# A change to a kernel

A Trainium2 kernel in Tile. Each change is traced through the code before it is run; then its result is given, and at the end why.

## The inputs

From the reference program:

~~~python
kernel_name = 'mk_cond_resid_d4_seqx_r4_9c0c0f'
~~~

The reference program's inputs, by name, type and shape:

~~~text
x: float32 [32, 64, 512]
itok_B_1_198: int32 [32]
itok_B_0_3: int32 [32]
itok_B_0_6: int32 [32]
itok_Bx257_0_4111: int32 [32, 257]
itok_B_37_3939: int32 [32]
L0_cond_weights: float32 [200, 64, 64]
L1_cond_W_base: float32 [512, 512]
L1_cond_Wt: float32 [512, 512]
L1_cond_A: float32 [4, 16, 512]
L1_cond_B_w: float32 [4, 512, 16]
L1_cond_Wp: float32 [512, 512]
L1_cond_scaling: float32 [4]
L2_cond_W: float32 [512, 512]
L2_cond_A: float32 [8, 16, 512]
L2_cond_Bm: float32 [8, 512, 16]
L2_cond_scalings: float32 [8]
L3_cond_Wq: float32 [512, 512]
L3_cond_Wk: float32 [256, 512]
L3_cond_Wv: float32 [256, 512]
L3_cond_Wo: float32 [512, 512]
L3_cond_q_norm_scale: float32 [64]
L3_cond_k_norm_scale: float32 [64]
L3_cond_k_blocks: float32 [4112, 4, 16, 64]
L3_cond_v_blocks: float32 [4112, 4, 16, 64]
~~~

## The kernel

This version passes the check below. Parts that the changes do not touch are left out, as marked.

~~~python
from contextlib import ExitStack
import concourse.bass as bass
import concourse.tile as tile
from concourse import mybir
from concourse._compat import with_exitstack
from concourse.masks import make_identity
F32 = mybir.dt.float32
I32 = mybir.dt.int32
AF = mybir.ActivationFunctionType
ALU = mybir.AluOpType
AX = mybir.AxisListType
PSUM = bass.MemoryType.PSUM
DRAM = bass.MemoryType.DRAM
B, T, D = 32, 64, 512
P = 128
NT = B * T // P
NC = D // P
H, G, HD = 8, 4, 64
BLOCK, NBLK, WINDOW = 16, 257, 256
WBLK = 21
WPOS = WBLK * BLOCK
KC = WPOS // 3
ENT = 5
E1, R1, E2, R2 = 4, 16, 8, 16
KV1, KVB = 3, 8
SCALE = 256.0**-0.5
EPS = 1e-6
BIG = 1e30
ROUND = 12582912.0
TWO_PI = 6.283185307179586
PI_1, PI_2, PI_3 = 6.28125, 0.0019350051879882812, 3.0199159819567e-07
PI_MAX = 3.1415925
@with_exitstack
def cond_resid_kernel(
    ctx: ExitStack,
    tc: tile.TileContext,
    x: bass.AP,
# ... lines 38 to 57 left out
    kns: bass.AP,
    cache: bass.AP,
    invf: bass.AP,
    out: bass.AP,
):
    nc = tc.nc
    ctx.enter_context(
        tc.manual_schedule(
            engines={mybir.EngineType.PE, mybir.EngineType.Pool, mybir.EngineType.SP}
# ... lines 67 to 72 left out
    const = ctx.enter_context(tc.tile_pool(name="const", bufs=1))
    wts = ctx.enter_context(tc.tile_pool(name="wts", bufs=1))
    keep = ctx.enter_context(tc.tile_pool(name="keep", bufs=1))
    dram = ctx.enter_context(tc.tile_pool(name="dram", bufs=1, space=DRAM))
    phase = ExitStack()
    lin = phase.enter_context(tc.tile_pool(name="lin", bufs=1))
    xs = phase.enter_context(tc.tile_pool(name="xs", bufs=2))
    ps_stack = ExitStack()
    ps_mm = ps_stack.enter_context(tc.tile_pool(name="ps_mm", bufs=8, space=PSUM))
    def far_side(stack, name, bufs):
        pool = tc.tile_pool(name=name, bufs=bufs, side="right", reuse_waits="tile")
        return stack.enter_context(pool)
    kvp = far_side(ctx, "kvp", KV1)
    newkv = dram.tile([B * T, 2 * G * HD], F32, name="newkv")
    windows = {b: dram.tile([KC, 6 * G * HD], F32, name=f"window{b}") for b in range(KV1, B)}
    ranked = dram.tile([E1 * R1 + E2 * R2, D], F32, name="ranked")
    def bank(name):
        return ps_mm.tile([P, 512], F32, tag="mm", name=name)
    cond_i = const.tile([P, B], I32, name="cond_i")
    kv_i = const.tile([P, B], I32, name="kv_i")
    kvq_i = const.tile([P, 1], I32, name="kvq_i")
    N1 = E1 * R1
    NG, GT = 4, 512
    PER = GT // P
    w0g = [lin.tile([P, PER, HD], F32, name=f"w0g{n}") for n in range(NG)]
    wds = [lin.tile([P, PER, P], F32, name=f"wd{n}") for n in range(2)]
    wq_s = wts.tile([P, NC, D], F32, name="wq_s")
    wkv_s = wts.tile([P, NC, D], F32, tag="kvo", name="wkv_s")
    prep_stack = ExitStack()
    prep = prep_stack.enter_context(tc.tile_pool(name="prep", bufs=1))
    NF = HD // 2
    ang = prep.tile([P, NT, NF], F32, name="ang")
    turns = prep.tile([P, NT * NF], F32, name="turns")
    red = prep.tile([P, NT * NF], F32, name="red")
    wbT_s = prep.tile([P, NC, D], F32, name="wbT_s")
    wb_s = prep.tile([P, NC, D], F32, name="wb_s")
    w2_s = prep.tile([P, NC, D], F32, name="w2_s")
    a2_s = prep.tile([P, NC, P], F32, name="a2_s")
    a1_s = prep.tile([P, NC, 2, N1], F32, name="a1_s")
    wt_s = prep.tile([P, NC, D], F32, name="wt_s")
    b1_s = prep.tile([P, NC, N1], F32, name="b1_s")
    wp_s = prep.tile([P, NC, D], F32, name="wp_s")
    iv = prep.tile([P, HD // 2], F32, name="iv")
    tab_i = prep.tile([P, NBLK], I32, name="tab_i")
    x0s = {}
    def load_rows(t, src, eng):
        eng.dma_start(t, src.rearrange("(c p) n -> p c n", p=P))
    def load_x(i):
        x0s[i] = xs.tile([P, D], F32, tag="x0", name=f"x0_{i}", bufs=6)
        nc.sync.dma_start(x0s[i], x[i * P : (i + 1) * P, :])
    part_i = const.tile([P, 1], I32, name="part_i")
    nc.gpsimd.iota(part_i, [[0, 1]], base=0, channel_multiplier=1)
    def part(op, by, name):
        ti = const.tile([P, 1], I32, name=name + "_i")
        nc.vector.tensor_scalar(ti, part_i, by, None, op0=op)
        tf = const.tile([P, 1], F32, name=name)
        nc.vector.tensor_copy(tf, ti)
        return tf
    t_p = part(ALU.bitwise_and, T - 1, "t_p")
    off_p = part(ALU.bitwise_and, BLOCK - 1, "off_p")
    e_p = part(ALU.logical_shift_right, 4, "e_p")
    q_p = part(ALU.logical_shift_right, 5, "q_p")
    eps_t = const.tile([P, 1], F32, name="eps_t")
    nc.vector.memset(eps_t, EPS * HD)
    seen = const.tile([P, 1], F32, name="seen")
    for c in range(NC):
        eng = nc.scalar if c % 2 else nc.sync
        eng.dma_start(wbT_s[:, c, :], wbT[c * P : (c + 1) * P, :])
    nc.sync.dma_start(cond_i, cond.partition_broadcast(P))
    nc.scalar.copy(seen, eps_t)
    for c in range(NC):
        nc.sync.dma_start(w2_s[:, c, :], w2T[c * P : (c + 1) * P, :])
    for q in range(4):
        nc.sync.dma_start(kvq_i[q * B : (q + 1) * B, :], kvlen.unsqueeze(1))
# ... lines 147 to 152 left out
    load_rows(a2_s, a2T, nc.sync)
    nc.sync.dma_start(iv, invf.partition_broadcast(P))
    adapters = []
    for name, idx, scal, ne in (("m_l1", idx1, scal1, E1), ("m_l2", idx2, scal2, E2)):
        ii = prep.tile([P, B], I32, name=name + "_i")
        nc.sync.dma_start(ii, idx.partition_broadcast(P))
        sb = prep.tile([P, ne], F32, name=name + "_s")
        nc.sync.dma_start(sb, scal.partition_broadcast(P))
        adapters.append((name, ne, ii, sb))
    for i in range(4):
        load_x(i)
    ident = const.tile([P, P], F32, name="ident")
    make_identity(nc, ident)
    for wd in wds:
        nc.gpsimd.memset(wd, 0.0)
    ones = const.tile([P, P], F32, name="ones")
    nc.vector.memset(ones, 1.0)
    cond_f = const.tile([P, B], F32, name="cond_f")
    nc.vector.tensor_copy(cond_f, cond_i)
    wrow = const.tile([P, NT], I32, name="wrow")
    for h in range(2):
        rows = slice(h * T, (h + 1) * T)
        mine = cond_f.rearrange("p (i h) -> p h i", h=2)[rows, h, :]
        nc.vector.tensor_scalar(
            wrow[rows, :], mine, float(T), t_p[rows, :], op0=ALU.mult, op1=ALU.add
        )
    def keep_given(w, c):
        diag = w[:, c, c * P : (c + 1) * P]
        nc.vector.tensor_tensor(diag, diag, ident, op=ALU.add)
    def product_T(f, w, name):
        pt = bank(name)
        for k in range(NC):
            nc.tensor.matmul(pt, lhsT=f(k), rhs=w[:, k, :], start=k == 0, stop=k == NC - 1)
        return pt
    for c in range(NC):
        keep_given(wbT_s, c)
    turned_w = [bank(f"pw_{k}") for k in range(NC)]
    for n in range(24):
        nc.tensor.transpose(turned_w[n % NC][:, :P], ident, ident)
    for ic in range(NC):
        for k in range(NC):
            nc.tensor.transpose(
                turned_w[k][:, ic * P : (ic + 1) * P], wbT_s[:, ic, k * P : (k + 1) * P], ident
            )
    for k in range(NC):
        copy = nc.scalar.copy if k % 2 else nc.vector.tensor_copy
        copy(wb_s[:, k, :], turned_w[k])
        keep_given(w2_s, k)
    def gather_w0(j):
        for n in range(PER):
            i = j * PER + n
            nc.gpsimd.indirect_dma_start(
                out=w0g[j][:, n, :],
                out_offset=None,
                in_=w0,
                in_offset=bass.IndirectOffsetOnAxis(ap=wrow[:, i : i + 1], axis=0),
            )
    WQ = WBLK // 3
    def iota_f(shape, pattern, base, mult, name, pool=prep):
        t = pool.tile(shape, F32, name=name)
        nc.gpsimd.iota(
            t, pattern, base=base, channel_multiplier=mult, allow_small_or_imprecise_dtypes=True
        )
        return t
    dist = iota_f([P, WPOS], [[-1, WPOS]], 0, 0, "dist", const)
    io_e = iota_f([P, R1], [[1, R1]], 0, 0, "io_e")
    io_slot = iota_f([P, NBLK], [[1, NBLK]], 0, 0, "io_slot")
    io_w = iota_f([P, WQ], [[1, WQ]], -WQ, 0, "io_w")
    ent_t = iota_f([KC, B, ENT], [[0, B], [BLOCK, ENT]], 0, 0, "ent_t")
    ent_base = iota_f([KC, B, ENT], [[T, B], [0, ENT]], 1, 0, "ent_base")
    sel = prep.tile([WQ, KC], F32, name="sel")
    nc.gpsimd.memset(sel, 1.0)
    nc.gpsimd.affine_select(
        sel, sel, [[1, KC]], ALU.is_ge, 0.0, base=0, channel_multiplier=-BLOCK
    )
    nc.gpsimd.affine_select(
        sel, sel, [[-1, KC]], ALU.is_ge, 0.0, base=BLOCK - 1, channel_multiplier=BLOCK
    )
    for j in range(2):
        gather_w0(j)
    for i in range(4, 6):
        load_x(i)
    nc.sync.dma_start(ranked[N1:, :], b2)
    def blocks_of(ki, n, name):
        p1 = const.tile([n, ki.shape[1]], I32, name=name + "_p1")
        nc.vector.tensor_scalar(p1, ki, 1, None, op0=ALU.add)
        nc.vector.tensor_scalar(p1, p1, 4, None, op0=ALU.arith_shift_right)
        ws = const.tile([n, ki.shape[1]], F32, name=name + "_ws")
        nc.vector.tensor_scalar(ws, p1, -float(BLOCK), 0.0, op0=ALU.add, op1=ALU.max)
        nc.vector.tensor_scalar(ws, ws, float(NBLK - WBLK), None, op0=ALU.min)
        s0i = const.tile([n, ki.shape[1]], I32, name=name + "_s0i")
        nc.vector.tensor_scalar(s0i, ki, 4, None, op0=ALU.arith_shift_right)
        s0 = const.tile([n, ki.shape[1]], F32, name=name + "_s0")
        nc.vector.tensor_copy(s0, s0i)
        return ws, s0
    wsc, s0c = blocks_of(kvq_i, P, "col")
    tab_f = prep.tile([P, NBLK], F32, name="tab_f")
    nc.vector.tensor_copy(tab_f, tab_i)
    first_q = const.tile([P, 1], F32, name="first_q")
    nc.vector.tensor_scalar(first_q, q_p, 0.0, None, op0=ALU.is_equal)
    origin = const.tile([P, 1], F32, name="origin")
    nc.vector.scalar_tensor_tensor(origin, s0c, float(WQ), wsc, op0=ALU.add, op1=ALU.subtract)
    nc.vector.scalar_tensor_tensor(origin, origin, first_q, wsc, op0=ALU.mult, op1=ALU.add)
    nc.vector.scalar_tensor_tensor(origin, q_p, float(WQ), origin, op0=ALU.mult, op1=ALU.add)
    want = prep.tile([P, WQ], F32, name="want")
    nc.vector.tensor_scalar(want, io_w, origin, None, op0=ALU.add)
    win = prep.tile([P, WQ], F32, name="win")
    hit = prep.tile([P, NBLK], F32, name="hit")
    for w in range(WQ):
        nc.vector.scalar_tensor_tensor(
            hit,
# ... lines 264 to 271 left out
    kv_f = const.tile([P, B], F32, name="kv_f")
    nc.vector.tensor_copy(kv_f, kv_i)
    pos = const.tile([P, NT], F32, name="pos")
    for h in range(2):
        rows = slice(h * T, (h + 1) * T)
        mine = kv_f.rearrange("p (i h) -> p h i", h=2)[rows, h, :]
        nc.vector.tensor_scalar(pos[rows, :], mine, t_p[rows, :], None, op0=ALU.add)
    nc.vector.tensor_scalar(dist, dist, t_p, None, op0=ALU.add)
    ws, s0 = blocks_of(kv_i, P, "row")
    kvmod = const.tile([P, B], F32, name="kvmod")
    nc.vector.scalar_tensor_tensor(kvmod, s0, -float(BLOCK), kv_f, op0=ALU.mult, op1=ALU.add)
    ncent = const.tile([P, B], F32, name="ncent")
    nc.vector.scalar_tensor_tensor(ncent, ws, -float(BLOCK), kv_f, op0=ALU.mult, op1=ALU.add)
    nc.vector.tensor_scalar(ncent, ncent, -(WINDOW - 1) / 2.0, None, op0=ALU.add)
    mm_s = lin.tile([P, NC, D], F32, name="mm_s")
    SETS, Q = B // 4, 4
    a_sel = lin.tile([P, NC, B, 2, R1], F32, name="a_sel")
    b_sel = {}
    m2T = prep.tile([P, D], F32, name="m2T")
    c12T = prep.tile([P, P], F32, name="c12T")
    p1 = prep.tile([N1, D], F32, name="p1")
    pbT = prep.tile([P, NC, N1], F32, name="pbT")
    nc.vector.memset(c12T, 0.0)
    winT = prep.tile([WQ, P], F32, name="winT")
    entd = prep.tile([B, B, ENT], F32, name="entd")
    def turn_win():
        pw = bank("pw")
        nc.tensor.transpose(pw[:WQ, :P], win, ident)
        nc.vector.tensor_copy(winT, pw[:WQ, :P])
        nc.vector.tensor_tensor(
            entd,
            ident[:B, :B].unsqueeze(2).to_broadcast([B, B, ENT]),
            win[:B, :ENT].unsqueeze(1).to_broadcast([B, B, ENT]),
            op=ALU.mult,
        )
    blk = const.tile([KC, 3 * B], F32, name="blk")
    old_row = const.tile([KC, 3 * B], I32, name="old_row")
    ent_blk = const.tile([KC, B * ENT], F32, name="ent_blk")
    def block_numbers():
        pb = bank("pb")
        nc.tensor.matmul(pb[:KC, : 3 * B], lhsT=sel, rhs=winT[:, B:], start=True, stop=True)
        nc.tensor.matmul(
            pb[:KC, 3 * B : 3 * B + B * ENT],
            lhsT=ones[:B, :KC],
            rhs=entd.rearrange("b c j -> b (c j)"),
            start=True,
            stop=True,
        )
        nc.vector.tensor_copy(blk, pb[:KC, : 3 * B])
        nc.vector.tensor_scalar(
            old_row, blk, float(BLOCK), off_p[:KC, :], op0=ALU.mult, op1=ALU.add
        )
        nc.vector.tensor_copy(ent_blk, pb[:KC, 3 * B : 3 * B + B * ENT])
    pms = [bank(f"pm_{ic}") for ic in range(NC)]
    for at in range(NC * NC):
        k, ic = divmod(at, NC)
        if at == 11:
            turn_win()
        if at == 14:
            block_numbers()
        nc.tensor.matmul(
            pms[ic],
            lhsT=wb_s[:, k, ic * P : (ic + 1) * P],
            rhs=w2_s[:, k, :],
            start=k == 0,
            stop=k == NC - 1,
        )
    for ic in range(NC):
        nc.scalar.copy(mm_s[:, ic, :], pms[ic])
    kvts, fetched = {}, []
    def gather_old(b):
        t = kvp.tile([KC, 3, 2 * G * HD], F32, tag="kvt", name=f"old_{b}")
        rows = const.tile([KC, 3], I32, name=f"at_{b}")
        nc.vector.tensor_copy(rows, old_row.rearrange("k (c b) -> k b c", c=3)[:, b, :])
        for c in range(3):
            nc.gpsimd.indirect_dma_start(
                out=t[:, c, :],
                out_offset=None,
                in_=cache,
                in_offset=bass.IndirectOffsetOnAxis(ap=rows[:, c : c + 1], axis=0),
            )
        for last in fetched:
            nc.sync.dma_start(windows[last], kvts[last].rearrange("k c n -> k (c n)"))
        fetched[:] = [b] if b >= KV1 else []
        kvts[b] = t
    old = list(range(B))[::-1]
    def gather_some(n):
        for _ in range(n):
            if old:
                gather_old(old.pop(0))
    gather_some(1)
    def product_64(f, w, dst, name):
        pt = bank(name)
        for k in (0, 2, 1, 3):
            h = k // 2 * N1
            nc.tensor.matmul(
                pt[h : h + N1, :], lhsT=f[:, k, :], rhs=w[:, k, :], start=k % 2 == 0, stop=k % 2 == 1
            )
        other = prep.tile([N1, D], F32, name=name + "_b")
        nc.scalar.copy(other, pt[N1:, :])
        return lambda: nc.vector.tensor_tensor(dst, pt[:N1, :], other, op=ALU.add)
    same_r = const.tile([P, R1], F32, name="same_r")
    nc.vector.tensor_scalar(same_r, io_e, off_p, None, op0=ALU.is_equal)
    at_i = const.tile([P, 1], I32, name="at_i")
    nc.vector.tensor_scalar(
        at_i, part_i, 4, E1 - 1, op0=ALU.logical_shift_right, op1=ALU.bitwise_and
    )
    e1_p = const.tile([P, 1], F32, name="e1_p")
    nc.vector.tensor_copy(e1_p, at_i)
    masks, index_f = [], []
    for (name, ne, ii, sb), ep in zip(adapters, (e1_p, e_p)):
        fi = prep.tile([P, B], F32, name=name + "_f")
        nc.vector.tensor_copy(fi, ii)
        index_f.append(fi)
        sx = prep.tile([P, ne], F32, name=name + "_x")
        sp = prep.tile([P, 1], F32, name=name + "_p")
# ... lines 388 to 396 left out
        m = prep.tile([P, B], F32, name=name)
        nc.vector.tensor_scalar(m, fi, ep, sp, op0=ALU.is_equal, op1=ALU.mult)
        masks.append(m)
    pick1 = prep.tile([P, B, R1], F32, name="pick1")
    pick2 = prep.tile([P, B, R1], F32, name="pick2")
# ... lines 402 to 408 left out
    m1T = prep.tile([P, D], F32, name="m1T")
# ... lines 410 to 412 left out
    pb1 = prep.tile([N1, D], F32, name="pb1")
    add_pb1 = product_64(b1_s, wp_s, pb1, "pb1p")
    xTs = {}
    def weights0(j):
        wd = wds[j % 2]
        for h in range(2):
            half = slice(h * T, (h + 1) * T)
            nc.vector.tensor_tensor(
                wd[half, :, half],
                w0g[j][half, :, :],
                ident[half, half].unsqueeze(1).to_broadcast([T, PER, T]),
                op=ALU.add,
            )
    def layer0(j):
        wd = wds[j % 2]
        t = xs.tile([P, NC, GT], F32, tag="xT", name=f"x1T_{j}", bufs=2)
        p0s = [bank(f"p0_{j}_{c}") for c in range(NC)]
        by_chunk = [(c, n) for c in range(NC) for n in range(PER)]
        for c, n in by_chunk if j else sorted(by_chunk, key=lambda at: at[1]):
            nc.tensor.matmul(
                p0s[c][:, n * P : (n + 1) * P],
                lhsT=x0s[j * PER + n][:, c * P : (c + 1) * P],
                rhs=wd[:, n, :],
                start=True,
                stop=True,
            )
        for c in range(NC):
            nc.scalar.copy(t[:, c, :], p0s[c])
        xTs[j] = t
    gather_some(1)
    weights0(0)
    weights0(1)
    add_pb1()
    pa2, pbs = bank("pa2"), bank("pbs")
    for k in range(NC):
        if k == NC - 1:
            for c in range(NC):
                nc.tensor.transpose(
                    pbs[:, c * N1 : (c + 1) * N1], pb1[:, c * P : (c + 1) * P], ident[:N1, :N1]
                )
            nc.scalar.copy(pbT, pbs[:, : NC * N1].rearrange("p (c n) -> p c n", c=NC))
        nc.tensor.matmul(
            pa2, lhsT=a2_s[:, k, :], rhs=wb_s[:, k, :], start=k == 0, stop=k == NC - 1
        )
    nc.scalar.copy(m2T, pa2)
    gather_some(1)
    trig = keep.tile([P, 2, NT, NF], F32, name="trig")
    nc.vector.tensor_tensor(
        ang,
        pos.unsqueeze(2).to_broadcast([P, NT, NF]),
        iv.unsqueeze(1).to_broadcast([P, NT, NF]),
        op=ALU.mult,
    )
    angf = ang.rearrange("p i f -> p (i f)")
    def turns_of(quarter):
        nc.vector.tensor_scalar(turns, angf, 1.0 / TWO_PI, quarter, op0=ALU.mult, op1=ALU.add)
        nc.vector.tensor_scalar(turns, turns, ROUND, None, op0=ALU.add)
        nc.vector.tensor_scalar(turns, turns, -ROUND, None, op0=ALU.add)
    def within_half(quarter):
        last = angf
        for part_of in (PI_1, PI_2, PI_3):
            nc.vector.scalar_tensor_tensor(
                red, turns, -part_of, last, op0=ALU.mult, op1=ALU.add
            )
            last = red
        nc.vector.tensor_scalar(red, red, quarter * TWO_PI, PI_MAX, op0=ALU.add, op1=ALU.min)
        nc.vector.tensor_scalar(red, red, -PI_MAX, None, op0=ALU.max)
    turns_of(0.25)
    within_half(0.25)
    gather_some(1)
    pc = bank("pc")
    for k in range(NC):
        nc.tensor.matmul(
            pc[:, :N1], lhsT=a2_s[:, k, :], rhs=pbT[:, k, :], start=k == 0, stop=k == NC - 1
        )
    nc.scalar.copy(c12T[:, N1:], pc[:, :N1])
    product_64(pbT, w2_s, p1, "p1p")()
    nc.sync.dma_start(ranked[:N1, :], p1)
    p12 = bank("p12")
    nc.tensor.matmul(
        p12, lhsT=c12T, rhs=pick2.rearrange("p b r -> p (b r)"), start=True, stop=True
    )
    nc.vector.tensor_tensor(
# ... lines 496 to 499 left out
    )
    layer0(0)
    for i in range(6, 10):
        load_x(i)
    load_rows(wkv_s, wkvT, nc.sync)
    load_rows(wq_s, wqT, nc.sync)
    gather_some(1)
    for half in range(2):
        chunks = range(2 * half, 2 * half + 2)
        picked = {(c, n): bank(f"psel_{c}_{n}") for c in chunks for n in range(2)}
        for c in chunks:
            nc.tensor.matmul(
                picked[c, 1],
                lhsT=m2T[:, c * P : (c + 1) * P],
                rhs=pick2.rearrange("p b r -> p (b r)"),
                start=True,
                stop=False,
            )
        for c in chunks:
            for n in range(2):
                rows = slice(n * N1, (n + 1) * N1)
                nc.tensor.matmul(
                    picked[c, n],
                    lhsT=m1T[rows, c * P : (c + 1) * P],
                    rhs=pick1[rows].rearrange("p b r -> p (b r)"),
                    start=n == 0,
                    stop=True,
                )
        for c in chunks:
            for n, copy in enumerate((nc.scalar.copy, nc.vector.tensor_copy)):
                copy(a_sel[:, c, :, n, :], picked[c, n].rearrange("p (b r) -> p b r", r=R1))
        gather_some(1)
    l_i = const.tile([P, 1], I32, name="l_i")
    nc.vector.tensor_scalar(
        l_i, part_i, 4, 1, op0=ALU.logical_shift_right, op1=ALU.bitwise_and
    )
    l_p = const.tile([P, 1], F32, name="l_p")
    nc.vector.tensor_copy(l_p, l_i)
    mine_e = const.tile([P, B], F32, name="mine_e")
    nc.vector.tensor_scalar(index_f[1], index_f[1], float(E1), None, op0=ALU.add)
    nc.vector.tensor_tensor(mine_e, index_f[1], index_f[0], op=ALU.subtract)
    nc.vector.scalar_tensor_tensor(
        mine_e, mine_e, l_p, index_f[0], op0=ALU.mult, op1=ALU.add
    )
    brow = const.tile([P, SETS], I32, name="brow")
    for q in range(Q):
        rows = slice(q * 2 * R1, (q + 1) * 2 * R1)
        nc.vector.tensor_scalar(
            brow[rows, :],
            mine_e.rearrange("p (s q) -> p q s", q=Q)[rows, q, :],
            float(R1),
            off_p[rows, :],
            op0=ALU.mult,
            op1=ALU.add,
        )
    own = const.tile([P, Q], F32, name="own")
    nc.vector.tensor_scalar(own, io_e[:, :Q], q_p, None, op0=ALU.is_equal)
    zs = {}
    def gather_ranked(j):
        b_sel[j] = xs.tile([P, 2, D], F32, tag="b_sel", name=f"b_sel_{j}")
        for n in range(2 * j, 2 * j + 2):
            nc.gpsimd.indirect_dma_start(
                out=b_sel[j][:, n % 2, :],
                out_offset=None,
                in_=ranked,
                in_offset=bass.IndirectOffsetOnAxis(ap=brow[:, n : n + 1], axis=0),
            )
    HT = GT // 2
    def ranks(j):
        pz = bank(f"z_{j}")
        for n in range(2):
            for c in range(NC):
                for h in range(2):
                    b = (n * 2 + h) * 2
                    nc.tensor.matmul(
                        pz[h * 4 * R1 : (h + 1) * 4 * R1, n * P : (n + 1) * P],
                        lhsT=a_sel[:, c, j * 2 * Q + b : j * 2 * Q + b + 2].rearrange(
                            "p b l r -> p (b l r)"
                        ),
                        rhs=xTs[j][:, c, b * T : (b + 2) * T],
                        start=c == 0,
                        stop=c == NC - 1,
                    )
        z = xs.tile([P, GT], F32, tag="z", name=f"zs_{j}", bufs=2)
        for n in range(2):
            nc.vector.tensor_tensor(
                z[:, n * HT : (n + 1) * HT].rearrange("p (h b t) -> p h b t", h=2, t=T),
                pz[:, n * P : (n + 1) * P]
                .rearrange("p (b t) -> p b t", t=T)
                .unsqueeze(1)
                .to_broadcast([P, 2, 2, T]),
                own.rearrange("p (h b) -> p h b", h=2).unsqueeze(3).to_broadcast([P, 2, 2, T]),
                op=ALU.mult,
            )
        zs[j] = z
    def layers12(j):
        into = x3p.tile([P, NC, GT], F32, name=f"x3T_{j}")
        pls = [bank(f"x3_{j}_{o}") for o in range(NC)]
        for o, pl in enumerate(pls):
            for c in range(NC):
                nc.tensor.matmul(
                    pl,
                    lhsT=mm_s[:, c, o * P : (o + 1) * P],
                    rhs=xTs[j][:, c, :],
                    start=c == 0,
                    stop=False,
                )
        for o, pl in enumerate(pls):
            for n in range(2):
                to = slice(n * HT, (n + 1) * HT)
                nc.tensor.matmul(
                    pl[:, to],
                    lhsT=b_sel[j][:, n, o * P : (o + 1) * P],
                    rhs=zs[j][:, to],
                    start=False,
                    stop=n == 1,
                )
            nc.scalar.copy(into[:, o, :], pl)
        xTs[j] = into
# ... lines 619 to 625 left out
    gains = const.tile([P, 2, 2, 2, NF], F32, name="gains")
    for n, (src, factor) in enumerate(((qns, -SCALE), (kns, 1.0))):
        g = prep.tile([P, HD], F32, name=f"g{n}")
        nc.sync.dma_start(g, src.partition_broadcast(P))
        nc.vector.tensor_scalar(g, g, 1.0, factor * HD**0.5, op0=ALU.add, op1=ALU.mult)
        nc.vector.tensor_copy(gains[:, n, 0], g.rearrange("p (s f) -> p s f", s=2))
        nc.vector.tensor_scalar(gains[:, n, 1, 0], g[:, NF:], -1.0, None, op0=ALU.mult)
        nc.vector.tensor_copy(gains[:, n, 1, 1], g[:, :NF])
    gather_ranked(0)
    gather_w0(2)
    gather_some(1)
    nc.vector.tensor_tensor(
        ent_t, ent_t, kvmod[:KC, :].unsqueeze(2).to_broadcast([KC, B, ENT]), op=ALU.subtract
    )
    nc.vector.tensor_scalar(ent_t, ent_t, off_p[:KC, :], None, op0=ALU.add)
    lim = const.tile([KC, B], F32, name="lim")
    nc.vector.tensor_scalar(
        lim, kv_f[:KC, :], -1.0, float(NBLK * BLOCK), op0=ALU.mult, op1=ALU.add
    )
    nc.vector.tensor_scalar(lim, lim, float(T), None, op0=ALU.min)
    ent_ok = prep.tile([KC, B, ENT], F32, name="ent_ok")
    nc.vector.tensor_tensor(
        ent_ok, ent_t, lim.unsqueeze(2).to_broadcast([KC, B, ENT]), op=ALU.is_lt
    )
    tf = ent_t.rearrange("p b j -> p (b j)")
    of = ent_ok.rearrange("p b j -> p (b j)")
    nc.vector.scalar_tensor_tensor(of, tf, 0.0, of, op0=ALU.is_ge, op1=ALU.mult)
    nc.vector.tensor_tensor(ent_t, ent_t, ent_base, op=ALU.add)
    ent_tok = const.tile([KC, B * ENT], F32, name="ent_tok")
    nc.vector.tensor_tensor(ent_tok, tf, of, op=ALU.mult)
    gather_some(1)
    gather_ranked(1)
    gather_w0(3)
    owner = const.tile([KC, 3 * B], F32, name="owner")
    new_row = const.tile([KC, 3 * B], I32, name="new_row")
    prep_stack.close()
    x3p = far_side(ctx, "x3p", 1)
    keepq = far_side(ctx, "keepq", 1)
    qw = far_side(ctx, "qw", 2)
    work_stack = ExitStack()
    work = far_side(work_stack, "work", 2)
    NOWN = 3 * B // NT
    def find_owners(i):
        m = work.tile([KC, NOWN, B * ENT], F32, tag="m", name=f"m_{i}", bufs=1)
        for n in range(NOWN):
            at = i * NOWN + n
            nc.vector.scalar_tensor_tensor(
                m[:, n, :],
                ent_blk,
                blk[:, at : at + 1],
                ent_tok,
                op0=ALU.is_equal,
                op1=ALU.mult,
            )
        nc.vector.tensor_reduce(owner[:, i * NOWN : (i + 1) * NOWN], m, axis=AX.X, op=ALU.max)
    tabs = {}
    def tables(j):
        for n in (1, 0):
            for i in range(j * PER, (j + 1) * PER):
                tabs[i, n] = qw.tile([P, 2, 2, NF], F32, tag=f"t{n}", name=f"t{n}_{i}", bufs=8)
                nc.vector.tensor_tensor(
                    tabs[i, n],
                    gains[:, n],
                    trig[:, :, i, :].unsqueeze(2).to_broadcast([P, 2, 2, NF]),
                    op=ALU.mult,
                )
    GW = G * HD
    qTs, qrs, nks = {}, {}, {}
    def tokens(i, c):
        return xTs[i // PER][:, c, (i % PER) * P : (i % PER + 1) * P]
    def turned_by(*args):
        for part_of in turning(*args):
            part_of()
    def turning(pool, src, nh, tab, dst, name):
        a = dst.rearrange("p (h d) -> p h d", d=HD)
        s3 = src.rearrange("p (h d) -> p h d", d=HD)
        r = pool.tile([P, nh, HD], F32, tag=f"rb{nh}", name=name, bufs=1)
        def cosines():
            nc.vector.tensor_tensor(
                a,
                s3,
                tab[:, 0].rearrange("p s f -> p (s f)").unsqueeze(1).to_broadcast([P, nh, HD]),
                op=ALU.mult,
            )
        def sines():
            for s in range(2):
                to = slice(s * NF, (s + 1) * NF)
                of = slice((1 - s) * NF, (2 - s) * NF)
                nc.vector.tensor_tensor(
                    r[:, :, to],
                    s3[:, :, of],
                    tab[:, 1, s, :].unsqueeze(1).to_broadcast([P, nh, NF]),
                    op=ALU.mult,
                )
        def both_of():
            nc.vector.tensor_tensor(a, a, r, op=ALU.add)
        return sines, cosines, both_of
    def sums(dst, ssum):
        nc.vector.tensor_reduce(
            ssum, dst.rearrange("p (h d) -> p h d", d=HD), axis=AX.X, op=ALU.add
        )
    def rooted(ssum):
        nc.scalar.activation(ssum, ssum, AF.Sqrt, bias=eps_t)
        nc.vector.reciprocal(ssum, ssum)
    def scaled(dst, rstd, nh):
        a = dst.rearrange("p (h d) -> p h d", d=HD)
        nc.vector.tensor_tensor(
            a, a, rstd.unsqueeze(2).to_broadcast([P, nh, HD]), op=ALU.mult
        )
    def keys_values(i, ssum):
        pkv = bank(f"pkv_{i}")
        for c in range(NC):
            nc.tensor.matmul(
                pkv, lhsT=tokens(i, c), rhs=wkv_s[:, c, :], start=c == 0, stop=c == NC - 1
            )
        nk = nks[i] = work.tile([P, 2 * GW], F32, tag="nk", name=f"nk_{i}", bufs=4)
        nc.scalar.activation(nk[:, :GW], pkv[:, :GW], AF.Square)
        sums(nk[:, :GW], ssum)
        nc.scalar.copy(nk[:, GW:], pkv[:, GW:])
        turned_by(work, pkv[:, :GW], G, tabs[i, 1], nk[:, :GW], f"kb_{i}")
    def put_keys(i):
        nc.sync.dma_start(newkv[i * P : (i + 1) * P, :], nks[i])
    def squares(dst, src):
        nc.scalar.activation(dst, src, AF.Square)
    def raw_queries(i, pq, kept=squares):
        for c in range(NC):
            nc.tensor.matmul(
                pq, lhsT=tokens(i, c), rhs=wq_s[:, c, :], start=c == 0, stop=c == NC - 1
            )
        qr = qrs[i] = qw.tile([P, D], F32, tag="qr", name=f"qr_{i}", bufs=4)
        kept(qr, pq)
    def queries(i, pq, ssum):
        raw_queries(i, pq)
        sums(qrs[i], ssum)
        turned_by(qw, pq, H, tabs[i, 0], qrs[i], f"qb_{i}")
    def sums_of(i, n, name):
        return qw.tile([P, n], F32, tag=f"ss{n}", name=f"{name}_{i}", bufs=3)
    def turn_queries(i, pt):
        pt = pt.rearrange("p (c t) -> p c t", c=NC)
        for c in range(NC):
            nc.tensor.transpose(pt[:, c, :], qrs[i][:, c * P : (c + 1) * P], ident)
        qTs[i] = keepq.tile([P, 2, 2, 2, T], F32, tag="qT", name=f"qT_{i}", bufs=NT - PER)
        for gp in range(2):
            nc.scalar.copy(
                qTs[i][:, gp].rearrange("p b h t -> p h b t"),
                pt[:, 2 * gp : 2 * gp + 2, :].rearrange("p h (b t) -> p h b t", b=2),
            )
    def turn_back(i):
        turn_queries(i, bank(f"qT_ps_{i}"))
    def both(i, stores):
        ss = sums_of(i, G + H, "ss")
        keys_values(i, ss[:, :G])
        queries(i, bank(f"pq_{i}"), ss[:, G:])
        if i - 2 in qrs and i - 2 not in qTs:
            turn_back(i - 2)
        rooted(ss)
        scaled(nks[i][:, :GW], ss[:, :G], G)
        scaled(qrs[i], ss[:, G:], H)
        put_keys(i)
        gather_some(stores)
    for i in range(10, 14):
        load_x(i)
    layers12(0)
    tables(0)
    gather_some(1)
    for i in range(3):
        find_owners(i)
    gather_some(1)
    ranks(1)
    weights0(2)
    weights0(3)
    gather_some(1)
    gather_ranked(2)
    tables(1)
    for i in range(3, 6):
        find_owners(i)
    gather_some(1)
    layers12(1)
    both(0, 1)
    gather_ranked(3)
    both(1, 1)
    both(2, 1)
    both(3, 2)
    layer0(2)
    for i in range(14, 16):
        load_x(i)
    both(4, 1)
    both(5, 1)
    both(6, 1)
    both(7, 2)
    ranks(2)
    turn_back(6)
    for i in range(6, 11):
        find_owners(i)
        if i % 2 == 0:
            gather_some(1)
    layer0(3)
    layers12(2)
    turn_back(7)
    ranks(3)
    for i in range(11, 16):
        find_owners(i)
        if i % 2:
            gather_some(1)
    none = const.tile([KC, 3 * B], F32, name="none")
    nc.vector.tensor_scalar(none, owner, 0.0, 2.0 * B * T, op0=ALU.is_equal, op1=ALU.mult)
    nc.vector.scalar_tensor_tensor(new_row, owner, -1.0, none, op0=ALU.add, op1=ALU.add)
    gather_some(1)
    tables(2)
    gather_some(1)
    tables(3)
    layers12(3)
    phase.close()
    def pool_of(name, bufs, **more):
        return ctx.enter_context(tc.tile_pool(name=name, bufs=bufs, reuse_waits="tile", **more))
    kvp2 = pool_of("kvp2", KVB - KV1)
    def load_old(b):
        pool = kvp if b % KVB < KV1 else kvp2
        kvts[b] = pool.tile([KC, 3, 2 * G * HD], F32, tag="kvt", name=f"kvt_{b}")
        nc.sync.dma_start(kvts[b].rearrange("k c n -> k (c n)"), windows[b])
    for i in range(8, 11):
        load_old(i - 8 + KV1)
        both(i, 1)
    for i in (6, 7):
        load_old(i)
    for i in range(11, NT):
        ss = sums_of(i, G, "kss")
        keys_values(i, ss)
        if i == 11:
# ... lines 855 to 859 left out
        put_keys(i)
    work_stack.close()
    wo_s = wts.tile([P, NC, D], F32, tag="kvo", name="wo_s")
    load_rows(wo_s, woT, nc.sync)
    def new_rows(b):
        rows = [new_row[:, c * B + b : c * B + b + 1] for c in range(3)]
        if b < KVB:
            now = const.tile([KC, 3], I32, name=f"now_{b}")
            nc.vector.tensor_copy(now, new_row.rearrange("k (c b) -> k b c", c=3)[:, b, :])
            rows = [now[:, c : c + 1] for c in range(3)]
        for c in range(3):
            nc.gpsimd.indirect_dma_start(
                out=kvts[b][:, c, :],
                out_offset=None,
                in_=newkv,
                in_offset=bass.IndirectOffsetOnAxis(ap=rows[c], axis=0),
                bounds_check=B * T - 1,
                oob_is_err=False,
            )
    att = pool_of("att", 2)
    rstds = {}
    def late_queries(i, pq):
        raw_queries(i, pq, nc.vector.tensor_copy)
        sq = qw.tile([P, D], F32, tag=f"rb{H}", name=f"sq_{i}", bufs=1)
        nc.scalar.activation(sq, pq, AF.Square)
        rstds[i] = att.tile([P, H], F32, tag="late", name=f"late_{i}", bufs=PER)
        return lambda: sums(sq, rstds[i])
# ... lines 887 to 898 left out
    ps_stack.close()
    ps_s = pool_of("ps_s", 3, space=PSUM)
    ps_t = pool_of("ps_t", 3, space=PSUM)
    ps_v = pool_of("ps_v", 1, space=PSUM)
    ps_f = pool_of("ps_f", 1, space=PSUM)
    kTs, mks, oTs, fars = {}, {}, {}, {}
    def mask_of(b):
        far = att.tile([P, WPOS], F32, tag="far", name=f"far_{b}", bufs=2)
        nc.scalar.activation(far, dist, AF.Square, bias=ncent[:, b : b + 1])
        fars[b] = far
    def mask_in(b):
        far = fars.pop(b)
        mk = att.tile([P, WPOS], F32, tag="mk", name=f"mk_{b}", bufs=2)
        nc.vector.tensor_scalar(mk, far, WINDOW * WINDOW / 4.0, BIG, op0=ALU.is_gt, op1=ALU.mult)
        mks[b] = mk
    def keys_of(b, gp):
        if gp == 0:
            kTs[b] = att.tile([P, 2, WPOS], F32, tag="kT", name=f"kT_{b}", bufs=3)
        pk = ps_t.tile([P, 512], F32, tag="tr", name=f"pk_{b}_{gp}")
        for c in range(3):
            nc.tensor.transpose(
                pk[:, c * KC : (c + 1) * KC],
                kvts[b][:, c, gp * P : (gp + 1) * P],
                ident[:KC, :KC],
            )
        nc.scalar.copy(kTs[b][:, gp, :], pk[:, :WPOS])
    def scores_of(b, gp):
        pss, both = [], []
        tot = att.tile([P, 2], F32, tag="tot", name=f"tot_{b}_{gp}", bufs=4)
        for g2 in range(2):
            rows = slice(g2 * HD, (g2 + 1) * HD)
            ps = ps_s.tile([P, 512], F32, tag="s", name=f"ps_{b}_{gp}_{g2}")
# ... lines 931 to 938 left out
        for g2, ps in enumerate(pss):
            s = att.tile([P, WPOS], F32, tag="s", name=f"s_{b}_{gp}_{g2}", bufs=9)
            low = att.tile([P, 1], F32, tag="low", name=f"low_{b}_{gp}_{g2}", bufs=8)
# ... lines 942 to 955 left out
        return both, tot
    def finish(both, tot):
        nc.vector.reciprocal(tot, tot)
        nc.vector.tensor_scalar(both[0], both[0], tot[:, 0:1], None, op0=ALU.mult)
        nc.scalar.mul(both[1], both[1], tot[:, 1:2])
        return both
    def turned(b, gp, both):
        pTs = []
        for g2, s in enumerate(both):
            pp = ps_t.tile([P, 512], F32, tag="tr", name=f"pp_{b}_{gp}_{g2}")
            for c in range(3):
                nc.tensor.transpose(
                    pp[:KC, c * P : (c + 1) * P], s[:, c * KC : (c + 1) * KC], ident
                )
            pT = att.tile([KC, 3, P], F32, tag="pT", name=f"pT_{b}_{gp}_{g2}", bufs=8)
            nc.vector.tensor_copy(pT.rearrange("k c q -> k (c q)"), pp[:KC, : 3 * P])
            pTs.append(pT)
        return pTs
    def values_of(b, pTs):
        po = ps_v.tile([P, 2, P], F32, tag="o", name=f"po_{b}")
# ... lines 976 to 986 left out
        if b % 2 == 0:
            oTs[b // 2] = att.tile([P, 2, 2, 2, T], F32, tag="oT", name=f"oT_{b // 2}", bufs=2)
# ... lines 989 to 993 left out
    def project(i, pfs):
        y = att.tile([P, D], F32, tag="y", name=f"y_{i}", bufs=2)
        n = D // len(pfs)
        for at, pf in enumerate(pfs):
# ... lines 998 to 1018 left out
    N = len(steps)
    ss, pTs = {}, {}
    for n in range(-5, N + 3):
# ... lines 1022 to 1025 left out
        if n == -5:
            late_queries(14, ps_v.tile([P, D], F32, tag="o", name="pq_14"))()
# ... lines 1028 to 1031 left out
        if n == -4:
            last_sums = late_queries(15, ps_f.tile([P, D], F32, tag="f", name="pq_15"))
        if n in (11, 19, 27, 35):
            i = NT - PER + n // 8 - 1
            turn_queries(i, ps_f.tile([P, D], F32, tag="f", name=f"qT_ps_{i}"))
# ... lines 1037 to 1040 left out
        if n % 4 == 1 and 0 <= (n - 5) // 4 < NT:
# ... lines 1042 to 1045 left out
            pfs = [ps_f.tile([P, D], F32, tag="f", name=f"pf_{i}")]
            if i == NT - 1:
                pfs.append(ps_v.tile([P, D], F32, tag="o", name="pf_end"))
# ... lines 1049 to 1071 left out
    def flat(v, *shape):
        return np.ascontiguousarray(v).reshape(shape)
    wq = a["L3_cond_Wq"].reshape(2, 2, 2, HD, D).transpose(0, 2, 1, 3, 4).reshape(D, D)
    wo = a["L3_cond_Wo"].reshape(D, 2, 2, 2, HD).transpose(1, 3, 2, 4, 0)
    cache = np.stack([a["L3_cond_k_blocks"], a["L3_cond_v_blocks"]], axis=2)
# ... lines 1077 to 1104 left out
def kernel(**inputs):
# ... lines 1106 to 1110 left out
    for name, a in _laid_out({k: np.asarray(v) for k, v in inputs.items()}).items():
        a = np.ascontiguousarray(a)
        arrays[f"in_{name}"] = a
        args.append(
            nc.dram_tensor(f"in_{name}", a.shape, mybir.dt.from_np(a.dtype), kind="ExternalInput").ap()
        )
    args.append(nc.dram_tensor("out_0", (B * T, D), F32, kind="ExternalOutput").ap())
# ... lines 1118 to 1122 left out
~~~

## The check

Each version is built for the chip and then run in the instruction-level simulator with its race detector on. The run must end, and the outputs must be finite and agree with the reference within bounds. A version can fail by a data race, a semaphore race, a deadlock, NaN or inf, wrong values, a read of memory that it has not written, or a refusal by the build. The simulator fills memory that was never written with NaN and refuses most reads of bytes that still belong to an earlier tile. Tile gives a tile its slot at its first write; tiles of one tag take their slots in the order in which the code first writes them, while other ready work may be reordered; a deadlock over slots is found when the kernel is built.

## Change 1, to the kernel above

~~~diff
--- before.py
+++ after.py
@@ -82,9 +82,9 @@
     def far_side(stack, name, bufs):
         pool = tc.tile_pool(name=name, bufs=bufs, side="right", reuse_waits="tile")
         return stack.enter_context(pool)
-    kvp = far_side(ctx, "kvp", KV1)
     newkv = dram.tile([B * T, 2 * G * HD], F32, name="newkv")
-    windows = {b: dram.tile([KC, 6 * G * HD], F32, name=f"window{b}") for b in range(KV1, B)}
+    WQ = WBLK // 3
+    windows = dram.tile([3 * B, WQ, BLOCK * 2 * G * HD], F32, name="windows")
     ranked = dram.tile([E1 * R1 + E2 * R2, D], F32, name="ranked")
     def bank(name):
         return ps_mm.tile([P, 512], F32, tag="mm", name=name)
@@ -207,7 +207,6 @@
                 in_=w0,
                 in_offset=bass.IndirectOffsetOnAxis(ap=wrow[:, i : i + 1], axis=0),
             )
-    WQ = WBLK // 3
     def iota_f(shape, pattern, base, mult, name, pool=prep):
         t = pool.tile(shape, F32, name=name)
         nc.gpsimd.iota(
@@ -304,8 +303,8 @@
             win[:B, :ENT].unsqueeze(1).to_broadcast([B, B, ENT]),
             op=ALU.mult,
         )
+    third = const.tile([3 * B, WQ], F32, name="third")
     blk = const.tile([KC, 3 * B], F32, name="blk")
-    old_row = const.tile([KC, 3 * B], I32, name="old_row")
     ent_blk = const.tile([KC, B * ENT], F32, name="ent_blk")
     def block_numbers():
         pb = bank("pb")
@@ -317,10 +316,12 @@
             start=True,
             stop=True,
         )
+        at = 3 * B + B * ENT
+        nc.tensor.matmul(
+            pb[: 3 * B, at : at + WQ], lhsT=winT[:, B:], rhs=ident[:WQ, :WQ], start=True, stop=True
+        )
+        nc.vector.tensor_copy(third, pb[: 3 * B, at : at + WQ])
         nc.vector.tensor_copy(blk, pb[:KC, : 3 * B])
-        nc.vector.tensor_scalar(
-            old_row, blk, float(BLOCK), off_p[:KC, :], op0=ALU.mult, op1=ALU.add
-        )
         nc.vector.tensor_copy(ent_blk, pb[:KC, 3 * B : 3 * B + B * ENT])
     pms = [bank(f"pm_{ic}") for ic in range(NC)]
     for at in range(NC * NC):
@@ -339,27 +340,32 @@
     for ic in range(NC):
         nc.scalar.copy(mm_s[:, ic, :], pms[ic])
     kvts, fetched = {}, []
-    def gather_old(b):
-        t = kvp.tile([KC, 3, 2 * G * HD], F32, tag="kvt", name=f"old_{b}")
-        rows = const.tile([KC, 3], I32, name=f"at_{b}")
-        nc.vector.tensor_copy(rows, old_row.rearrange("k (c b) -> k b c", c=3)[:, b, :])
-        for c in range(3):
-            nc.gpsimd.indirect_dma_start(
-                out=t[:, c, :],
-                out_offset=None,
-                in_=cache,
-                in_offset=bass.IndirectOffsetOnAxis(ap=rows[:, c : c + 1], axis=0),
-            )
-        for last in fetched:
-            nc.sync.dma_start(windows[last], kvts[last].rearrange("k c n -> k (c n)"))
-        fetched[:] = [b] if b >= KV1 else []
-        kvts[b] = t
-    old = list(range(B))[::-1]
+    PARTS = 4
+    PART = BLOCK * 2 * G * HD // PARTS
+    parts = cache.rearrange("(n o) d -> n (o d)", o=BLOCK // PARTS)
+    def gather_old(w, h):
+        t = oldp.tile([3 * B, PART], F32, tag="old", name=f"old_{w}_{h}", bufs=2)
+        at = const.tile([3 * B, 1], I32, name=f"at_{w}_{h}")
+        nc.vector.tensor_scalar(
+            at, third[:, w : w + 1], float(PARTS), float(h), op0=ALU.mult, op1=ALU.add
+        )
+        nc.gpsimd.indirect_dma_start(
+            out=t,
+            out_offset=None,
+            in_=parts,
+            in_offset=bass.IndirectOffsetOnAxis(ap=at, axis=0),
+        )
+        put_fetched()
+        fetched.append((t, w, h))
+    def put_fetched():
+        for t, w, h in fetched:
+            nc.sync.dma_start(windows[:, w, h * PART : (h + 1) * PART], t)
+        fetched.clear()
+    old = [(w, h) for w in range(WQ) for h in range(PARTS)]
     def gather_some(n):
         for _ in range(n):
             if old:
-                gather_old(old.pop(0))
-    gather_some(1)
+                gather_old(*old.pop(0))
     def product_64(f, w, dst, name):
         pt = bank(name)
         for k in (0, 2, 1, 3):
@@ -439,7 +445,6 @@
         for c in range(NC):
             nc.scalar.copy(t[:, c, :], p0s[c])
         xTs[j] = t
-    gather_some(1)
     weights0(0)
     weights0(1)
     add_pb1()
@@ -455,7 +460,6 @@
             pa2, lhsT=a2_s[:, k, :], rhs=wb_s[:, k, :], start=k == 0, stop=k == NC - 1
         )
     nc.scalar.copy(m2T, pa2)
-    gather_some(1)
     trig = keep.tile([P, 2, NT, NF], F32, name="trig")
     nc.vector.tensor_tensor(
         ang,
@@ -479,7 +483,6 @@
         nc.vector.tensor_scalar(red, red, -PI_MAX, None, op0=ALU.max)
     turns_of(0.25)
     within_half(0.25)
-    gather_some(1)
     pc = bank("pc")
     for k in range(NC):
         nc.tensor.matmul(
@@ -503,7 +506,6 @@
         load_x(i)
     load_rows(wkv_s, wkvT, nc.sync)
     load_rows(wq_s, wqT, nc.sync)
-    gather_some(1)
     for half in range(2):
         chunks = range(2 * half, 2 * half + 2)
         picked = {(c, n): bank(f"psel_{c}_{n}") for c in chunks for n in range(2)}
@@ -528,7 +530,6 @@
         for c in chunks:
             for n, copy in enumerate((nc.scalar.copy, nc.vector.tensor_copy)):
                 copy(a_sel[:, c, :, n, :], picked[c, n].rearrange("p (b r) -> p b r", r=R1))
-        gather_some(1)
     l_i = const.tile([P, 1], I32, name="l_i")
     nc.vector.tensor_scalar(
         l_i, part_i, 4, 1, op0=ALU.logical_shift_right, op1=ALU.bitwise_and
@@ -633,7 +634,6 @@
         nc.vector.tensor_copy(gains[:, n, 1, 1], g[:, :NF])
     gather_ranked(0)
     gather_w0(2)
-    gather_some(1)
     nc.vector.tensor_tensor(
         ent_t, ent_t, kvmod[:KC, :].unsqueeze(2).to_broadcast([KC, B, ENT]), op=ALU.subtract
     )
@@ -653,7 +653,6 @@
     nc.vector.tensor_tensor(ent_t, ent_t, ent_base, op=ALU.add)
     ent_tok = const.tile([KC, B * ENT], F32, name="ent_tok")
     nc.vector.tensor_tensor(ent_tok, tf, of, op=ALU.mult)
-    gather_some(1)
     gather_ranked(1)
     gather_w0(3)
     owner = const.tile([KC, 3 * B], F32, name="owner")
@@ -664,6 +663,7 @@
     qw = far_side(ctx, "qw", 2)
     work_stack = ExitStack()
     work = far_side(work_stack, "work", 2)
+    oldp = far_side(work_stack, "oldp", 2)
     NOWN = 3 * B // NT
     def find_owners(i):
         m = work.tile([KC, NOWN, B * ENT], F32, tag="m", name=f"m_{i}", bufs=1)
@@ -776,6 +776,7 @@
         ss = sums_of(i, G + H, "ss")
         keys_values(i, ss[:, :G])
         queries(i, bank(f"pq_{i}"), ss[:, G:])
+        gather_some(stores)
         if i - 2 in qrs and i - 2 not in qTs:
             turn_back(i - 2)
         rooted(ss)
@@ -787,65 +788,65 @@
         load_x(i)
     layers12(0)
     tables(0)
-    gather_some(1)
     for i in range(3):
         find_owners(i)
-    gather_some(1)
     ranks(1)
     weights0(2)
     weights0(3)
-    gather_some(1)
     gather_ranked(2)
     tables(1)
     for i in range(3, 6):
         find_owners(i)
-    gather_some(1)
+    gather_some(2)
     layers12(1)
     both(0, 1)
     gather_ranked(3)
     both(1, 1)
     both(2, 1)
-    both(3, 2)
+    both(3, 1)
     layer0(2)
     for i in range(14, 16):
         load_x(i)
     both(4, 1)
     both(5, 1)
     both(6, 1)
-    both(7, 2)
+    both(7, 1)
     ranks(2)
     turn_back(6)
     for i in range(6, 11):
         find_owners(i)
-        if i % 2 == 0:
-            gather_some(1)
+        gather_some(1)
     layer0(3)
     layers12(2)
     turn_back(7)
     ranks(3)
     for i in range(11, 16):
         find_owners(i)
-        if i % 2:
-            gather_some(1)
+        gather_some(1)
+    put_fetched()
     none = const.tile([KC, 3 * B], F32, name="none")
     nc.vector.tensor_scalar(none, owner, 0.0, 2.0 * B * T, op0=ALU.is_equal, op1=ALU.mult)
     nc.vector.scalar_tensor_tensor(new_row, owner, -1.0, none, op0=ALU.add, op1=ALU.add)
-    gather_some(1)
     tables(2)
-    gather_some(1)
     tables(3)
     layers12(3)
     phase.close()
     def pool_of(name, bufs, **more):
         return ctx.enter_context(tc.tile_pool(name=name, bufs=bufs, reuse_waits="tile", **more))
-    kvp2 = pool_of("kvp2", KVB - KV1)
+    kvp = pool_of("kvp", KVB)
     def load_old(b):
-        pool = kvp if b % KVB < KV1 else kvp2
-        kvts[b] = pool.tile([KC, 3, 2 * G * HD], F32, tag="kvt", name=f"kvt_{b}")
-        nc.sync.dma_start(kvts[b].rearrange("k c n -> k (c n)"), windows[b])
+        kvts[b] = kvp.tile([KC, 3, 2 * G * HD], F32, tag="kvt", name=f"kvt_{b}")
+        nc.sync.dma_start(
+            kvts[b],
+            windows.rearrange("(q b) w (o d) -> b q (w o) d", q=3, o=BLOCK)[b].rearrange(
+                "q k d -> k q d"
+            ),
+        )
+    for i in range(KV1):
+        load_old(i)
     for i in range(8, 11):
         load_old(i - 8 + KV1)
-        both(i, 1)
+        both(i, 0)
     for i in (6, 7):
         load_old(i)
     for i in range(11, NT):
~~~

### Trace

1. The hunks in order.
 - Pool `kvp` (right side, 3 slots) goes. The dict `windows` becomes one DRAM tile [96, 7, 8192], and `WQ` moves up.
 - `old_row` goes and `third` [96, 7] F32 in `const` arrives. `block_numbers` gains a third matmul into bank `pb` and a copy out.
 - `gather_old(b)` becomes `gather_old(w, h)`: tag `old`, 2 slots, [96, 2048], index tile `at_w_h`, source `parts`. `put_fetched` stores to `windows`.
 - The early `gather_some` calls go. `oldp` is opened in `work_stack`. `both` gains a second `gather_some(stores)`, and later call counts change.
 - `kvp` is opened on the left after `phase.close()` with 8 slots. `load_old` reads a rearranged `windows`, and loads of 0 to 2 are added.

2. New matmul: `pb[: 3 * B, at : at + WQ]`, `lhsT=winT[:, B:]`, `rhs=ident[:WQ, :WQ]`. `winT` is [7, 128], so lhsT is [7, 96], rhs is [7, 7] and the output is [96, 7]. K is 7 on both sides. `at` = 96 + 160 = 256, so columns 256 to 262 of a 512-column bank. Does its `start=True` harm the two earlier products in the same bank? The Trainium skill's PSUM page says `first_mm` clears bits and not data, and all three are single-shot groups, so nothing later accumulates. The results stay. `winT` is written by `turn_win` at trip 11, and `block_numbers` runs at trip 14. `third` = `pb[:96, 256:263]` is a VectorE PSUM read with an F32 SBUF output: legal.

3. What does `third` hold? `third[q*32+b, w]` = `win[32 + q*32 + b, w]`. The old path had `blk[k, q*32+b]` = the same win entry with w = k//16, by the two `affine_select` bounds 0 <= k-16w <= 15. Same numbers.

4. Index and source. The old gather took row blk*16 + off of 512 elements from `cache`. `parts` merges 4 rows (`o=BLOCK // PARTS` = 4), so each row has 2048 elements = `PART`. `at` = third*4 + h names cache rows blk*16+4h .. +3. Check: blk=5, h=3 gives parts row 23, cache rows 92 to 95 = 5*16+12..15. Correct. The F32 to I32 conversion uses mult and add on exact small integers, the same form as the removed `old_row`. The output is [96, 2048], the index [96, 1]. `_laid_out` is partly left out; the removed 512-wide row gather already fixes the row width.

5. Store and load layouts. Store: `windows[:, w, h * PART : (h + 1) * PART]` is [96, 2048] and places position o = 4h + r at offset o*512. Load: "(q b) w (o d) -> b q (w o) d" with q=3, o=16; w stride 8192 = 16*512, so (w o) merges with stride 512 and length 112. `[b]` gives [3, 112, 512], then [112, 3, 512]. The tile `kvts[b]` is [112, 3, 512]. Sample: k=37, q=2, b=3: row 67, w=2, o=5; the old value was win row 99, w=37//16=2, off=37&15=5. Equal. The SBUF side steps partitions in dim 0 only, and the last dim is contiguous at 2 KiB. Descriptors: 336 over 16 engines, far below 65,535.

6. Are all 28 pieces (7*4) fetched before the loads? Calls: `gather_some(2)` gives 2. `both(0..7, 1)` at first sight gives 8, then five find_owners trips and five more give 20: eight short?

7. Correction to step 6: the diff adds a `gather_some(stores)` after `queries` but leaves the one after `put_keys(i)` in place. Each `both(i, 1)` therefore gathers twice: 2 + 16 + 5 + 5 = 28. `old` is exactly empty after find_owners(15). The closing `put_fetched()` stores piece (6, 3). The removed calls also summed visibly to the old 32 (31 before `both(8, 1)`, the 32nd in it), so no hidden call is presumed. `both(8..10, 0)` adds none.

8. Slots of tag `old`. Gather n writes slot n%2 and needs the store of n-2 complete. Gather 0: nothing to store. Gather 1: then store 0. Gather 2 waits for store 0, already issued on SP before it in code order; then store 1. Middle, gather 14 waits for store 12, issued inside gather 13. Last, gather 27 waits for store 25, issued inside gather 26; store 27 comes from the closing call. Could SP and Pool wait crosswise? A store waits for an earlier gather and a gather for an earlier store; every wait points backwards in code order, and `load_x` waits on `layer0` products, not on gathers. `at_w_h` depends on `third` alone and has its own const slot. No cycle.

9. Order of DRAM accesses. Does anything put the 28 stores before the loads? Both are SP DMAs, and queue order does not order a read after an earlier DMA's write of the same bytes. The protection is that `windows` is a Tile tile, so Tile records write then read and emits a completion wait. The old stores of `windows[last]` and their loads relied on the same mechanism. Every load touches all 28 column ranges of its three rows; each range is written by exactly one store, so no NaN byte is left.

10. The pool `kvp` with 8 slots: `load_old` is called for 0, 1, 2, then 3, 4, 5 in the loop, then 6, 7. First writes are in b order, so the tiles take their slots in that order; `b % KVB < KV1` split them over two pools before. The first writes reuse `lin`/`xs` bytes after `phase.close()`; their readers, the last of them the `layers12(3)` matmuls, precede in code, and `reuse_waits="tile"` applies. `put_keys(8)` behind them on SP does not feed `layers12(3)`. `new_rows` overwrites parts of `kvts[b]` after the load, a tracked write after write.

11. Space, phase period. Removed: 3*6144 = 18432 on the right. Added: 2*8192 = 16384. `const` loses `old_row` (384) and 32 `at_b` tiles at 32 B (1024), and gains `third` (32) and 28 tiles at 32 B (896). A net fall in a configuration that already fit.

12. Space after `phase.close()`, with `oldp` still open: const about 9900, wts 16384, keep 4096, kvp 49152, x3p 4*8192 = 32768, keepq 12*2048 = 24576, qw about 18850, work 3840+8192+1024 = 13056, oldp 16384. Sum about 185,200 bytes against about 212,800. With `att` instead of work and oldp, the sum is the earlier one less the `const` saving, since 18 KiB + 30 KiB became 48 KiB. `oldp` is opened after `work` and both close together in `work_stack`.

13. Names: `WQ` is defined before `windows` and before its later uses; `oldp` is bound before the first `gather_old` call (`gather_some(2)`, after the pool opens); `put_fetched` is bound before any call; `at` inside `block_numbers` is local. Uses of `old_row` are all in removed lines. `gather_some` no longer runs before prep closes, so no early gather needs `oldp`.

14. Weighing: no printed line yields a fault. The riskiest new access is `load_old` reading `windows` through a regrouped view written by 28 column stores; it closes with the 28 count, the trailing `put_fetched()`, and the dependency on the single tile. The remainder is the builder's treatment of the wide indirect row and the regrouped DRAM view. The forecast is that the version passes.

Verdict before the run: it passes the check (chance of passing: 87 in 100).

### Result

The version passed the check.

## Why change 1 passed

A near version produced NaN or inf:

~~~text
NonfiniteError: windows_80 has 135168 nan elements, 78.57142857142857%
~~~

From that version to this one:

~~~diff
--- before.py
+++ after.py
@@ -347,5 +347,7 @@
         t = oldp.tile([3 * B, PART], F32, tag="old", name=f"old_{w}_{h}", bufs=2)
         at = const.tile([3 * B, 1], I32, name=f"at_{w}_{h}")
-        nc.vector.tensor_scalar(at, third[:, w : w + 1], float(PARTS), float(h), op0=ALU.mult, op1=ALU.add)
+        nc.vector.tensor_scalar(
+            at, third[:, w : w + 1], float(PARTS), float(h), op0=ALU.mult, op1=ALU.add
+        )
         nc.gpsimd.indirect_dma_start(
             out=t,
@@ -775,4 +777,5 @@
         keys_values(i, ss[:, :G])
         queries(i, bank(f"pq_{i}"), ss[:, G:])
+        gather_some(stores)
         if i - 2 in qrs and i - 2 not in qTs:
             turn_back(i - 2)
@@ -795,23 +798,23 @@
     for i in range(3, 6):
         find_owners(i)
-    gather_some(1)
+    gather_some(2)
     layers12(1)
     both(0, 1)
     gather_ranked(3)
-    both(1, 0)
+    both(1, 1)
     both(2, 1)
-    both(3, 0)
+    both(3, 1)
     layer0(2)
     for i in range(14, 16):
         load_x(i)
     both(4, 1)
-    both(5, 0)
+    both(5, 1)
     both(6, 1)
-    both(7, 0)
+    both(7, 1)
     ranks(2)
     turn_back(6)
     for i in range(6, 11):
         find_owners(i)
-    gather_some(1)
+        gather_some(1)
     layer0(3)
     layers12(2)
@@ -820,5 +823,6 @@
     for i in range(11, 16):
         find_owners(i)
-    gather_some(1)
+        gather_some(1)
+    put_fetched()
     none = const.tile([KC, 3 * B], F32, name="none")
     nc.vector.tensor_scalar(none, owner, 0.0, 2.0 * B * T, op0=ALU.is_equal, op1=ALU.mult)
~~~

The place most easily broken is the count of gathers. `old` lists 7 × 4 = 28 pieces of `windows`, and each `load_old(b)` reads three rows across all 28. The passing code makes 2 + 8 × 2 + 5 + 5 = 28 gathers: `both` calls `gather_some(stores)` twice, and the last two of the four `find_owners` loops gather on each trip. Each gather stores only the piece before it, so the last store comes from the added `put_fetched()`.

The near version gathers 1 + 4 + 1 + 1 = 7 pieces before the loads. Its `both` gathers once, four of its first eight calls pass 0, and `gather_some(1)` stands outside the loops. Without `put_fetched()` only 6 pieces are stored. That leaves 22 of 28, which is 78.57%. One window has 112 × 3 × 512 = 172032 elements, and 22 × 3 × 2048 = 135168, exactly the message's count.

The deciding rule comes from the check, which fills unwritten memory with NaN, and the message confirms it. Tile's dependency tracking orders a load only behind stores that the code issues and cannot supply a missing one. The regrouped address map keeps every sampled element at its old place.

The trace in hindsight. The forecast was right. Step 7 decided it, correcting the twenty gathers of step 6 to 2 + 16 + 5 + 5 = 28 and naming the closing `put_fetched()`; step 9 tied this to NaN.

Step 8 is false in "`load_x` waits on `layer0` products, not on gathers". `load_x(14)` reuses the slot of `x0_8`, read by `layer0(2)`, which needs `weights0(2)` and so `gather_w0(2)` on Pool. That gather stands before every gather of `old`, so no cycle follows.

Step 4 took the row width of `cache` from the removed gather, since `_laid_out` is partly left out. The pass settles for the simulator the builder's handling of the wide indirect row and the regrouped view; a chip run is not run.

To carry over. When a change cuts a staged DRAM buffer into pieces stored one step late, multiply out every call that moves a piece, including calls kept inside helpers. Compare the total with the pieces the first load reads, and find the flush of the last one.
